# A change to a kernel

A Trainium2 kernel in raw Bass. Each change is traced through the code before it is run; then its result is given, and at the end why.

## The inputs

From the reference program:

~~~python
kernel_name = 'mk_adaln_d1_jaxref_r4_a59ed6'
~~~

The reference program's inputs, by name, type and shape:

~~~text
L0_attn_x: float32 [1, 2048, 1024]
L0_attn_A_log: float32 [1024, 16]
L0_attn_D: float32 [1024]
L0_attn_x_proj_w: float32 [64, 1024]
L0_attn_dt_proj_w: float32 [1024, 32]
L0_attn_dt_proj_b: float32 [1024]
L0_ffn_gate_w: float32 [2752, 1024]
L0_ffn_up_w: float32 [2752, 1024]
L0_ffn_down_w: float32 [1024, 2752]
L0_ffn_gate_a: float32 [16, 1024]
L0_ffn_gate_b: float32 [2752, 16]
L0_ffn_up_a: float32 [16, 1024]
L0_ffn_up_b: float32 [2752, 16]
L0_ffn_down_a: float32 [16, 2752]
L0_ffn_down_b: float32 [1024, 16]
L0_c: float32 [1, 1024]
L0_wmod: float32 [1024, 6144]
~~~

## The kernel

This version passes the check below. Parts that the changes do not touch are left out, as marked.

~~~python
from contextlib import ExitStack
import concourse.bass as bass
from concourse import mybir
ALU = mybir.AluOpType
ACT = mybir.ActivationFunctionType
F32 = mybir.dt.float32
F32R = mybir.dt.float32r
P = 128
D = 1024
ND = D // P
TOKENS = 2048
CH = [256, 320, 368, 368, 368, 368]
# ... lines 13 to 19 stand in the diff
NH = -(-HID // P)
LORA = 16
LORA_AT = HID % P
EPS = 1e-5
PAIRS = ND // 2
GROUPS = NS * PAIRS
LOG1P = [0.9999999403953552, -0.4999949336051941, 0.3331909477710724, -0.24842961132526398,
         0.19105929136276245, -0.13663087785243988, 0.07822412997484207, -0.029504142701625824,
# ... lines 28 to 31 left out
NF = len(FACTORS)
MOD_ORDER = [1, 0, 2, 3, 4, 5]
CA, SA, GA, SB, CB, GB = range(6)
MOD_COLS = 256
MOD_BLOCKS = 6 * D // MOD_COLS
MOD_SLOTS = 5
MOD_EACH = D // MOD_COLS
ROW_SLOTS = 4
PARTS = [(0, 7), (7, 14), (14, NH)]
PART_MAX = 8
UNITS = [("lora_a", 0, 0)]
for part, (k0, k1) in enumerate(PARTS):
    for j in range(k0 + (part > 0), min(k1 + 1, NH)):
        UNITS += [("gate", part, j), ("up", part, j)]
    UNITS += [("lora_down", part, 0)] + [("down", part, m) for m in range(ND)]
NU = len(UNITS)
LAST_UP = max(u for u, unit in enumerate(UNITS) if unit[0] == "up")
GU_COLS = (ND + 1) * P
TD_COLS = LORA_AT + LORA
# ... lines 51 to 57 stand in the diff
def lo_cols(u):
    kind, part, _ = UNITS[u]
    n = PARTS[part][1] - PARTS[part][0]
    return {"lora_a": ND * P, "gate": GU_COLS, "up": GU_COLS, "lora_down": n * TD_COLS, "down": n * P}[kind]
def raw_cols(u):
    return min(lo_cols(u), ND * P)
def passes(u):
    kind, part, _ = UNITS[u]
    n = PARTS[part][1] - PARTS[part][0]
    return {"lora_a": 3 * ND, "gate": 3 * ND + 1, "up": 3 * ND + 1}.get(kind, 3 * n)
LN_ORDER = [(0, 0), (0, 1), (1, 0)] + [x for c in range(1, CHUNKS) for x in ([(0, c + 1)] if c + 1 < CHUNKS else []) + [(1, c)]]
def ln_index(k, c):
    return LN_ORDER.index((k, c))
def group_id(c, n):
    return GROUPS * c + n
def state_of(c, n):
    return divmod(n, PAIRS) if c else (n % NS, n // NS)
def rows_before(c):
    return 0 if c == 0 else GROUPS + NS * (c - 1)
def row_id(c, n):
    return n if c == 0 else rows_before(c) + n // PAIRS
def row_state(k):
    return (0, k % NS) if k < GROUPS else (1 + (k - GROUPS) // NS, (k - GROUPS) % NS)
def last_group_of_row(k):
    if k < GROUPS:
        return k
    c, s = divmod(k - GROUPS, NS)
    return group_id(c + 1, PAIRS * s + PAIRS - 1)
# ... lines 86 to 92 left out
    for k, kind in enumerate(("dt", "sp", "soft", "keep")):
# ... lines 94 to 96 left out
def head(c, n):
    out = []
    for kind, i in HEAD_AT.get(n, []):
        if kind in ("sum", "sq", "rstd"):
            out.append((kind, 0, c))
        elif kind in ("cen", "norm", "aff"):
            out.append((kind, 0, c, i))
        elif kind in ("proj", "xs"):
            out.append((kind, c))
        else:
            out.append((kind, c, i))
    return out
def tail(c, n):
    return [(kind, 1, c) if kind in ("sum", "sq", "rstd") else (kind, 1, c, i) for kind, i in TAIL_AT.get(n, [])]
def weight(p):
    kind = p[0]
    if kind == "grp":
        return 3 * v_time(0) + 5.3 * CH[p[1]] / 960 + 0.3
    if kind in ("cen", "norm"):
# ... lines 116 to 118 left out
    if kind == "rstd":
        return 4 * v_time(CH[p[2]])
    return 0.1
def tail_pieces(c):
    out = []
    for n in range(LEAD):
        out += [(("grp", c + 1, n), 0)] if c + 1 < CHUNKS else [((None,), 3)]
        out += [(p, 0) for p in tail(c, n)]
    return out
def period_pieces(c):
    if c + 1 == CHUNKS:
        return []
    out = []
    for n in range(LEAD, GROUPS):
        out.append((("grp", c + 1, n), 0))
        if c + 2 < CHUNKS:
            out += [(p, 0) for p in head(c + 2, n)]
    out += tail_pieces(c + 1)
    return [(p, w or weight(p)) for p, w in out]
# ... lines 138 to 194 stand in the diff
    total, full = sum(w for _, w in pieces), sum(passes(u) for u in range(NU))
    at, done, u, ended = [[] for _ in range(NU)], 0.0, 0, passes(0)
    for piece, w in pieces:
        while u + 1 < NU and done / total * SCAN_SHARE * full >= ended:
            u += 1
            ended += passes(u)
        if piece[0] is not None:
            at[u].append(piece)
        done += w
    return at
PIECES = [pieces_at(c) for c in range(CHUNKS)]
def bank_plan():
    order = list(FIRST)
    for c in range(CHUNKS):
        for u in range(NU):
            order += PIECES[c][u] + [("unit", c, u)]
    place = {item: i for i, item in enumerate(order)}
    held = range(place["first",], place["evac", PAIRS - 1] + 1)
    def free_at(item):
        kind = item[0]
# ... lines 215 to 217 left out
        if kind in ("sum", "sq"):
            return place[("cen" if kind == "sum" else "norm", *item[1:], PAIRS - 1)]
        return place[{"proj": ("xs", *item[1:]), "dt": ("keep", *item[1:]), "row": ("rowc", *item[1:]), "col": ("late", *item[1:])}[kind]]
    bank, before, last = {}, {}, [None] * BANKS
    for i, item in enumerate(order):
        if item[0] not in ("unit", "sum", "sq", "proj", "dt", "row", "col"):
            continue
        end = free_at(item)
# ... lines 226 to 230 left out
BANK, BEFORE = bank_plan()
def build(nc, x_t, mod_w, cT, ident, x_proj, dt_proj, dt_bias, a_log, d_vec, w_la, w_gu, w_td, w_dn, out_t):
    lo_dram = nc.dram_tensor("lo_scratch", (NU, P, SLOT), F32, kind="Internal").ap()
    with ExitStack() as ctx:
        def sb(name, shape, dt=F32, to=ctx):
            return to.enter_context(nc.sbuf_tensor(name, shape, dt))
        def sem(name):
            return ctx.enter_context(nc.semaphore(name))
        y = sb("y", [P, 3, ND, TM])
        hb = sb("hb", [P, 2, ND, TM])
        dtb = sb("dtb", [P, 2, ND, TM])
        ring = sb("ring", [P, RING, 2, TM])
        c_row = sb("c_row", [P, C_SLOTS, TM])
        xs = sb("xs", [P, 2, TM], F32R)
        eb = sb("eb", [P, 2, TM])
        sqb = sb("sqb", [P, NF - 1, TM])
        seed = sb("seed", [P, TM])
        ts = sb("ts", [P, TM], F32R)
        tda = sb("tda", [P, TM])
        hid = sb("hid", [P, 2, TM])
# ... lines 251 to 257 left out
        sel = sb("sel", [P, 64], F32R)
        ones = sb("ones", [P, P])
        vec = sb("vec", [P, 4, ND])
        aneg = sb("aneg", [P, ND * NS])
        hst = sb("hst", [P, NS * ND])
        mod = sb("mod", [P, 6, ND])
        gad = sb("gad", [P, ND])
        small = sb("small", [P, 2, ND])
        consts = sb("consts", [P, 1 + NF])
        epsc = consts[:, 0:1]
        with ExitStack() as early:
            modw = sb("modw", [P, MOD_SLOTS, ND, MOD_COLS], to=early)
# ... lines 270 to 274 left out
        FP = ctx.enter_context(nc.psum_tensor("FP", [P, BANKS, 512], F32))
        SC = ctx.enter_context(nc.psum_tensor("SC", [P, 4, 512], F32))
# ... lines 277 to 281 left out
        d_kept = [sem(f"lo_stored{s}") for s in range(HI_SLOTS)]
# ... lines 283 to 287 left out
        pe_b, pe_c, pe_y, pe_unit = sem("b_ready"), sem("c_ready"), sem("y_summed"), sem("unit_done")
# ... lines 289 to 292 left out
        a_da = [sem(f"decay{a}_ready") for a in range(2)]
        a_bc, a_save = sem("c_copied"), sem("state_kept")
        a_hi, a_ts, a_th, a_hh = sem("weight_hi_ready"), sem("lora_rounded"), sem("tanh_ready"), sem("hidden_hi_ready")
        v_const, v_c, v_mod, v_modstep, v_late = sem("vector_const_ready"), sem("silu_c"), sem("mod_ready"), sem("mod_step"), sem("mod_cols_copied")
        v_prep = sem("prep_lo_ready_by_vector")
        v_cen, v_step, v_norm = sem("centered"), sem("rstd_step"), sem("normed")
        v_xs, v_soft, v_add, v_u = sem("xs_split"), sem("factor_used"), sem("dt_ready"), sem("u_ready")
        v_dbx, v_ev = sem("dbx_ready"), sem("y_evacuated")
        v_scan = [sem(f"scan{a}_done") for a in range(2)]
        v_used, v_hlo = sem("unit_used"), sem("lora_lo_ready")
        g_prep, g_lo, g_hc, g_add, g_ini = sem("prep_lo_ready"), sem("pass_lo_ready"), sem("state_c_ready"), sem("y_added"), sem("y_started")
# ... lines 304 to 310 left out
        def tile_of(t, c, i):
            return t[:, c % 2, i, 0:CH[c]]
        def bank_of(*item):
            return FP[:, BANK[item], 0:CH[item[2] if item[0] in ("sum", "sq") else item[1]]]
        def bank_free(engine, *item):
# ... lines 316 to 319 left out
            if kind == "unit":
                engine.wait_ge(v_used, user[1] * NU + user[2] + 1)
            elif kind == "sum":
                engine.wait_ge(v_cen, PAIRS * (ln_index(user[1], user[2]) + 1))
            elif kind == "sq":
                engine.wait_ge(v_norm, PAIRS * (ln_index(user[1], user[2]) + 1))
            elif kind == "proj":
                engine.wait_ge(v_xs, user[1] + 1)
            elif kind == "dt":
                engine.wait_ge(a_keep, ND * user[1] + user[2] + 1)
            elif kind == "row":
                engine.wait_ge(a_row, user[1] + 1)
            else:
                engine.wait_ge(v_late, user[1] + 1)
        def group_after(c, n):
            if n + 1 < GROUPS:
                return c, n + 1
            return (c + 1, 0) if c + 1 < CHUNKS else None
        def lo_loads(g):
            s = g % HI_SLOTS
            return len([k for k in range(s, g + 1, HI_SLOTS) if k >= NU or k not in OTF])
        def ypair(c, q):
            return y[:, c % 3, 2 * q:2 * q + 2, 0:CH[c]]
        def over_pair(bank):
            return bank.unsqueeze(1).to_broadcast([P, 2, bank.shape[1]])
# ... lines 345 to 357 stand in the diff
            else:
                engine.wait_ge(g_add, GROUPS * c)
        def ring_free(engine, c, n):
            before = group_id(c, n) - RING
            if 0 <= before < GROUPS:
                engine.wait_ge(pe_y, before + 1)
            elif before >= GROUPS:
                engine.wait_ge(g_add, before - GROUPS + 1)
# ... lines 366 to 374 left out
        def _(sp):
            def load_mod(b):
                if b >= MOD_SLOTS:
                    sp.wait_ge(pe_row, b - MOD_SLOTS + 1)
                sp.dma_start(modw[:, b % MOD_SLOTS, :, :], mod_w[b]).then_inc(d_mod[b % MOD_SLOTS], 16)
            def load_prep(i):
# ... lines 381 to 384 left out
                sp.dma_start(shaped(raw[:, i % RAW_SLOTS, 0:lo_cols(u)], src), src).then_inc(d_prep[i % RAW_SLOTS], 16)
# ... lines 386 to 456 left out
            for g in range(CHUNKS * NU):
                c, u = divmod(g, NU)
                if u == 0 and c:
                    store_out(c - 1, ND - 1)
                    if c + 2 < CHUNKS:
                        load_x(c + 2)
                if g + AHEAD_RAW < CHUNKS * NU:
# ... lines 464 to 466 left out
                if g + HI_SLOTS < CHUNKS * NU:
                    load_lo(g + HI_SLOTS)
                if u and UNITS[u - 1][:2] == ("down", len(PARTS) - 1):
                    store_out(c, UNITS[u - 1][2])
            store_out(CHUNKS - 1, ND - 1)
            for c in range(max(0, CHUNKS - 3), CHUNKS):
                sp.wait_ge(d_out[c % 3], 16 * ND * (c // 3 + 1))
        @block.tensor
        def _(pe):
            mm = nc.tensor.matmul
# ... lines 477 to 484 stand in the diff
                bank_free(pe, "col", b)
                for i in range(MOD_COLS // P):
                    last = mm(FP[:, BANK["col", b], i:i + 1], mrow[0:1, b % ROW_SLOTS, i * P:(i + 1) * P], ones[0:1, 0:1], start=True, stop=True)
                last.then_inc(pe_col, 1)
            def tile_sum(bank, of, T):
                for i in range(ND):
                    last = mm(bank, ones[:, :], of[:, i, 0:T], start=(i == 0), stop=(i == ND - 1))
                return last
            def c_bcast(k):
                c, s = row_state(k)
# ... lines 495 to 506 stand in the diff
                T = CH[0]
                pe.wait_ge(g_hc, n + 1)
                if s == 0 and q:
                    pe.wait_ge(v_ev, q)
                elif n == 0:
                    pe.wait_ge(a_keep, ND // PAIRS)
                    pe.wait_ge(v_late, 3 * MOD_EACH)
                mm(FP[:, 0, 0:2 * T].rearrange("p (a t) -> p a t", a=2), eye[:, 64:], ring[:, n % RING, :, 0:T],
                   start=(s == 0), stop=(s == NS - 1)).then_inc(pe_y, 1)
            def piece(p):
# ... lines 517 to 522 stand in the diff
                    _, k, c = p
                    if k:
                        y_summed(pe, c)
                    else:
                        pe.wait_ge(d_x[c % 3], 16 * (c // 3 + 1))
                    bank_free(pe, *p)
                    tile_sum(bank_of(*p), y[:, c % 3, :, :], CH[c]).then_inc(pe_sum, 1)
                elif kind == "sq":
                    _, k, c = p
                    pe.wait_ge(a_sq, PAIRS * (ln_index(k, c) + 1))
                    bank_free(pe, *p)
                    tile_sum(bank_of(*p), dtb[:, c % 2, :, :], CH[c]).then_inc(pe_sq, 1)
                elif kind == "proj":
                    c = p[1]
                    pe.wait_ge(a_h, PAIRS * (c + 1))
# ... lines 538 to 542 left out
                    for i in range(ND):
                        last = mm(bank_of(*p), xpw[:, i, :], tile_of(hb, c, i), start=(i == 0), stop=(i == ND - 1))
                    last.then_inc(pe_xp, 1)
                elif kind == "dt":
                    _, c, i = p
                    T = CH[c]
                    if i == 0:
                        pe.wait_ge(v_xs, c + 1)
                    bank_free(pe, *p)
                    at = slice(i * P, (i + 1) * P)
# ... lines 553 to 567 stand in the diff
                        if c == 1 and n < 2:
                            add_states(GROUPS - 2 + n)
                        k = row_id(c, n) + 1
                        if k < rows_before(CHUNKS):
                            if n % PAIRS == 0:
                                c_bcast(k)
                            elif n % PAIRS == 2:
                                b_bcast(k)
            def products(out, pairs, start=True, stop=True):
                n = len(pairs)
                for k, ((w_hi, w_lo), (x_hi, x_lo)) in enumerate(pairs):
                    for e, (w, x) in enumerate(((w_hi, x_hi), (w_hi, x_lo), (w_lo, x_hi))):
                        last = mm(out, w, x, start=(start and k == 0 and e == 0), stop=(stop and k == n - 1 and e == 2))
                return last
            def unit(c, u):
                kind, part, j = UNITS[u]
                g, T = c * NU + u, CH[c]
                s, bank = g % HI_SLOTS, BANK["unit", c, u]
# ... lines 586 to 588 left out
                if c == 0 and u in OTF:
                    pe.wait_ge(g_lo, OTF.index(u) + 1)
# ... lines 591 to 593 left out
                if kind == "lora_a":
                    pe.wait_ge(g_h2, PAIRS * (c + 1))
                if kind in ("lora_a", "gate", "up"):
                    out = FP[:, bank, 0:T]
                    last = products(out, [((hi[:, k * P:(k + 1) * P], lo[:, k * P:(k + 1) * P]), (xhi[:, k, 0:T], xlo[:, k, 0:T]))
                                          for k in range(ND)], stop=(kind == "lora_a"))
                    if kind != "lora_a":
                        if j == 0:
                            pe.wait_ge(v_used, c * NU + 1)
                        last = mm(out, lo[:, ND * P:], ts[:, 0:T], start=False, stop=True)
                else:
# ... lines 605 to 613 left out
                    last = products(out, pairs[-1:], start=False)
                last.then_inc(pe_unit, 1)
            pe.wait_ge(v_const, 1)
            pe.wait_ge(v_c, 2)
            for p in FIRST:
                piece(p)
            for c in range(CHUNKS):
# ... lines 621 to 625 left out
        def _(act):
            A = nc.scalar.activation
            def decay(c, n):
                s, q = state_of(c, n)
                g = group_id(c, n)
                if c == 0 and s == 0:
                    act.wait_ge(a_keep, 2 * q + 2)
                elif c and n == 0:
# ... lines 634 to 648 stand in the diff
                for a in range(2):
                    act.wait_ge(v_scan[a], group_id(c, n) + 1)
                A(hst[:, s * ND + 2 * q:s * ND + 2 * q + 2], ring[:, n % RING, :, T - 1], ACT.Copy).then_inc(a_save, 1)
            def hi_part(u, s, r):
                w = raw_cols(u)
                hi = A(whi[:, s, 0:w], raw[:, r, 0:w], ACT.Copy)
                if UNITS[u][0] in ("gate", "up"):
                    hi = A(whi[64:128, s, w:], raw[64:128, r, w:], ACT.Copy)
                return hi
            def prep_hi(i):
                act.wait_ge(d_prep[i % RAW_SLOTS], 16 * (i // RAW_SLOTS + 1))
                if i >= HI_SLOTS:
                    prep_ready(act, i - HI_SLOTS)
                hi_part(PREP[i], i % HI_SLOTS, i % RAW_SLOTS).then_inc(a_prep, 1)
            def piece(p):
                kind = p[0]
                if kind == "consts":
                    act.wait_ge(d_const, N_CONST)
                    A(aneg[:, :], aneg[:, :], ACT.Exp).then_inc(a_const, 1)
                    A(dhi[:, :], dtw, ACT.Copy).then_inc(a_const, 1)
                    A(sel[:, :], eye[:, 0:64], ACT.Copy).then_inc(a_const, 1)
                elif kind == "rowc":
# ... lines 671 to 674 left out
                    A(mrow[0:1, b % ROW_SLOTS, :], FP[0:1, BANK["row", b], 0:MOD_COLS], ACT.Copy).then_inc(a_row, 1)
                elif kind == "prep":
                    prep_hi(p[1])
                elif kind == "cen":
                    _, k, c, q = p
# ... lines 680 to 683 left out
                elif kind == "rstd":
                    _, k, c = p
                    li, row = ln_index(k, c), seed[:, 0:CH[c]]
# ... lines 687 to 689 left out
                    A(row, bank_of("sq", k, c), ACT.Ln, scale=1.0 / D, bias=epsc).then_inc(a_ln, 1)
                    act.wait_ge(a_ln, li + 1)
                    A(row, row, ACT.Exp, scale=-0.5).then_inc(a_rs, 1)
                elif kind == "aff":
                    _, k, c, q = p
                    act.wait_ge(v_norm, PAIRS * ln_index(k, c) + q + 1)
                    if k == 0:
                        if c == 0 and q == 0:
                            act.wait_ge(v_mod, 1)
                        for i in (2 * q, 2 * q + 1):
                            last = A(tile_of(hb, c, i), tile_of(hb, c, i), ACT.Identity, scale=modc(CA, i), bias=modc(SA, i))
                        last.then_inc(a_h, 1)
                    else:
# ... lines 703 to 707 left out
                        for i in (2 * q, 2 * q + 1):
                            A(xhi[:, i, 0:CH[c]], tile_of(hb, c, i), ACT.Identity, scale=modc(CB, i), bias=modc(SB, i))
                            last = A(tile_of(hb, c, i), tile_of(hb, c, i), ACT.Identity, scale=modc(CB, i), bias=modc(SB, i))
                        last.then_inc(a_h2, 1)
                elif kind == "ini":
                    _, c, q = p
                    if c == 0 and q == 0:
                        act.wait_ge(v_mod, 2)
                    act.wait_ge(a_h, PAIRS * c + q + 1)
                    if c:
                        act.wait_ge(v_add, ND * c)
# ... lines 719 to 725 stand in the diff
                    act.wait_ge(pe_xp, c + 1)
                    if c >= 2:
                        act.wait_ge(pe_c, rows_before(c - 1))
                        act.wait_ge(pe_dt, ND * (c - 1))
                    A(xs[:, c % 2, 0:CH[c]], bank_of("proj", c), ACT.Copy).then_inc(a_xs, 1)
                elif kind == "sp":
                    _, c, i = p
                    T, t = CH[c], ND * c + i
                    bank, e = bank_of("dt", c, i), eb[:, t % 2, 0:T]
                    act.wait_ge(pe_dt, t + 1)
                    act.wait_ge(pe_sq, ln_index(0, c) + 1)
                    if t >= 2:
                        act.wait_ge(v_soft, NF * (t - 2) + 1)
                    A(e, bank, ACT.Abs, bias=vec[:, 0, i:i + 1])
                    A(tile_of(dtb, c, i), bank, ACT.Relu, bias=vec[:, 0, i:i + 1]).then_inc(a_part, 1)
                    act.wait_ge(a_part, t + 1)
# ... lines 742 to 748 stand in the diff
                            act.wait_ge(v_soft, NF * (t - 1) + f + 1)
                        A(sqb[:, f - 1, 0:T], e, ACT.Square, scale=RS, bias=consts[:, 1 + f:2 + f]).then_inc(a_fac, 1)
                elif kind == "keep":
                    _, c, i = p
                    t = ND * c + i
                    act.wait_ge(v_u, t + 1)
                    A(tile_of(dtb, c, i), bank_of("dt", c, i), ACT.Copy).then_inc(a_keep, 1)
# ... lines 756 to 770 stand in the diff
                act.wait_ge(d_raw[r], 16 * (g // RAW_SLOTS + 1))
                if g >= HI_SLOTS:
                    act.wait_ge(pe_unit, g - HI_SLOTS + 1)
                else:
                    preps_done(act)
                if c == 0 and u in OTF:
                    hi_part(u, s, r).then_inc(a_hi, 1)
                else:
                    A(whi[:, s, 0:w], raw[:, r, 0:w], ACT.Copy).then_inc(a_hi, 1)
            def before(c, u):
                kind, part, j = UNITS[u]
                g, T = c * NU + u, CH[c]
                if kind == "lora_a":
                    act.wait_ge(pe_unit, g + 1)
                    A(ts[:, 0:T], FP[:, BANK["unit", c, u], 0:T], ACT.Copy).then_inc(a_ts, 1)
                elif kind == "gate":
# ... lines 787 to 789 left out
                    A(hid[:, j % 2, 0:T], FP[:, BANK["unit", c, u], 0:T], ACT.Tanh, scale=0.5).then_inc(a_th, 1)
            def after(c, u):
                kind, part, j = UNITS[u]
                g, T = c * NU + u, CH[c]
                if kind == "up":
                    act.wait_ge(v_used, g + 1)
                    A(hhi[:, j % PART_MAX, 0:T], hid[:, j % 2, 0:T], ACT.Copy).then_inc(a_hh, 1)
                elif kind == "lora_down" and part == len(PARTS) - 1:
                    act.wait_ge(v_used, g + 1)
                    at = slice(LORA_AT, LORA_AT + LORA)
                    A(hhi[at, (NH - 1) % PART_MAX, 0:T], hid[at, NH % 2, 0:T], ACT.Copy).then_inc(a_hh, 1)
# ... lines 801 to 807 left out
            for c in range(CHUNKS):
                for u in range(NU):
                    g = c * NU + u
                    last = UNITS[(g - 1) % NU][0] if g else None
# ... lines 812 to 824 left out
        def _(dve):
            V = nc.vector
            def dbx(c, n):
                T = CH[c]
# ... lines 829 to 837 left out
            def mod_vectors(n):
# ... lines 839 to 848 left out
                dve.wait_ge(v_late, MOD_EACH * (2, 3, 6)[n])
                if n == 0:
                    then(V.tensor_scalar(mod[:, CA, :], mod[:, CA, :], 1.0, None, ALU.add))
                    V.tensor_scalar(aneg[:, :], aneg[:, :], -1.0, None, ALU.mult).then_inc(v_mod, 1)
                elif n == 1:
                    then(away_from_zero(mod[:, GA, :]))
                    V.tensor_tensor(gad[:, :], mod[:, GA, :], vec[:, 1, :], ALU.mult).then_inc(v_mod, 1)
                else:
                    then(V.tensor_scalar(mod[:, CB, :], mod[:, CB, :], 1.0, None, ALU.add))
                    away_from_zero(mod[:, GB, :]).then_inc(v_mod, 1)
                dve.wait_ge(v_mod, n + 1)
            def piece(p):
                kind = p[0]
                if kind == "mod":
                    mod_vectors(p[1])
                elif kind == "consts":
                    dve.wait_ge(a_const, 3)
                    V.tensor_tensor(dlo[:, :], dtw, dhi[:, :].bitcast(F32), ALU.subtract).then_inc(v_const, 1)
                elif kind == "late":
                    b = p[1]
                    n, part = divmod(b, MOD_EACH)
                    w = MOD_COLS // P
                    dve.wait_ge(pe_col, b + 1)
# ... lines 872 to 878 stand in the diff
                            dve.wait_ge(d_kept[s], 16 * (i // HI_SLOTS))
                        V.tensor_tensor(wlo[:, s, 0:w], raw[:, i % RAW_SLOTS, 0:w], whi[:, s, 0:w].bitcast(F32), ALU.subtract).then_inc(v_prep, 1)
                elif kind == "cen":
                    _, k, c, q = p
                    if q == 0:
                        dve.wait_ge(pe_sum, ln_index(k, c) + 1)
                        if k == 0 and c >= 2:
                            dve.wait_ge(g_h2, PAIRS * (c - 1))
                    V.scalar_tensor_tensor(out=pair_of(hb, c, q), in0=over_pair(bank_of("sum", k, c)), scalar=-1.0 / D,
                                           in1=ypair(c, q), op0=ALU.mult, op1=ALU.add).then_inc(v_cen, 1)
                elif kind == "rstd":
                    _, k, c = p
                    li = ln_index(k, c)
                    bank, row = bank_of("sq", k, c), seed[:, 0:CH[c]]
                    dve.wait_ge(a_rs, li + 1)
                    V.tensor_scalar(bank, bank, 1.0 / D, EPS, ALU.mult, ALU.add).then_inc(v_step, 1)
                    dve.wait_ge(v_step, 4 * li + 1)
                    V.scalar_tensor_tensor(out=bank, in0=bank, scalar=-0.5, in1=row, op0=ALU.mult, op1=ALU.mult).then_inc(v_step, 1)
                    dve.wait_ge(v_step, 4 * li + 2)
                    V.tensor_tensor(bank, bank, row, ALU.mult).then_inc(v_step, 1)
                    dve.wait_ge(v_step, 4 * li + 3)
                    V.scalar_tensor_tensor(out=bank, in0=bank, scalar=1.5, in1=row, op0=ALU.add, op1=ALU.mult).then_inc(v_step, 1)
                    dve.wait_ge(v_step, 4 * li + 4)
                elif kind == "norm":
                    _, k, c, q = p
                    V.tensor_tensor(pair_of(hb, c, q), pair_of(hb, c, q), over_pair(bank_of("sq", k, c)), ALU.mult).then_inc(v_norm, 1)
                elif kind == "xs":
                    c = p[1]
                    T = CH[c]
                    dve.wait_ge(a_xs, c + 1)
                    V.tensor_tensor(xs[64:128, c % 2, 0:T], FP[64:128, BANK["proj", c], 0:T], xs[64:128, c % 2, 0:T].bitcast(F32), ALU.subtract).then_inc(v_xs, 1)
                elif kind == "soft":
                    _, c, i = p
# ... lines 912 to 914 left out
                    V.scalar_tensor_tensor(out=bank, in0=bank, scalar=FACTORS[0][1], in1=eb[:, t % 2, 0:T], op0=ALU.add, op1=ALU.mult).then_inc(v_soft, 1)
                    for f in range(1, NF):
                        dve.wait_ge(a_fac, NF * t + f + 1)
                        dve.wait_ge(v_soft, NF * t + f)
                        V.scalar_tensor_tensor(out=bank, in0=sqb[:, f - 1, 0:T], scalar=FACTORS[f][1], in1=bank, op0=ALU.add, op1=ALU.mult).then_inc(v_soft, 1)
                    dve.wait_ge(v_soft, NF * (t + 1))
                    V.tensor_tensor(bank, bank, tile_of(dtb, c, i), ALU.add).then_inc(v_add, 1)
                    dve.wait_ge(v_add, t + 1)
                    dve.wait_ge(a_ini, PAIRS * c + i // 2 + 1)
                    V.scalar_tensor_tensor(out=tile_of(hb, c, i), in0=bank, scalar=modc(GA, i), in1=tile_of(hb, c, i),
                                           op0=ALU.mult, op1=ALU.mult).then_inc(v_u, 1)
                elif kind == "first":
                    dbx(0, 0)
                elif kind == "grp":
                    _, c, n = p
                    T = CH[c]
                    s, q = state_of(c, n)
                    g = group_id(c, n)
                    if group_after(c, n):
                        dbx(*group_after(c, n))
                    dve.wait_ge(v_dbx, g + 1)
                    if c and q == 0:
                        dve.wait_ge(a_save, 3 * NS + s + 1 if c == 1 else group_id(c - 1, n) + PAIRS)
                    for a in range(2):
# ... lines 939 to 945 stand in the diff
                    dve.wait_ge(pe_y, NS * (q + 1))
                    dve.wait_ge(g_ini, PAIRS)
                    V.tensor_tensor(ypair(0, q), FP[:, 0, 0:2 * T].rearrange("p (a t) -> p a t", a=2), ypair(0, q), ALU.add).then_inc(v_ev, 1)
            def used(c, u):
                kind, part, j = UNITS[u]
                g, T = c * NU + u, CH[c]
                bank = FP[:, BANK["unit", c, u], 0:T]
                h = hid[:, j % 2, 0:T]
                dve.wait_ge(pe_unit, g + 1)
                if kind == "lora_a":
                    dve.wait_ge(a_ts, c + 1)
                    V.tensor_tensor(ts[32:64, 0:T], FP[32:64, BANK["unit", c, u], 0:T], ts[32:64, 0:T].bitcast(F32), ALU.subtract)
                    V.tensor_tensor(ts[96:128, 0:T], FP[96:128, BANK["unit", c, u], 0:T], ts[96:128, 0:T].bitcast(F32), ALU.subtract).then_inc(v_used, 1)
                elif kind == "gate":
                    dve.wait_ge(a_th, c * NH + j + 1)
                    V.scalar_tensor_tensor(out=h, in0=h, scalar=1.0, in1=bank, op0=ALU.add, op1=ALU.mult).then_inc(v_used, 1)
                elif kind == "up":
                    dve.wait_ge(v_used, g)
                    V.scalar_tensor_tensor(out=h, in0=h, scalar=0.5, in1=bank, op0=ALU.mult, op1=ALU.mult).then_inc(v_used, 1)
                elif kind == "lora_down":
                    at = slice(LORA_AT, LORA_AT + LORA)
                    of = FP[at, BANK["unit", c, u], 0:T]
                    if part == 0:
                        V.tensor_copy(tda[at, 0:T], of).then_inc(v_used, 1)
                    else:
                        dve.wait_ge(v_used, c * NU + unit_at("lora_down", part - 1, 0) + 1)
                        if part < len(PARTS) - 1:
                            V.tensor_tensor(tda[at, 0:T], of, tda[at, 0:T], ALU.add).then_inc(v_used, 1)
# ... lines 974 to 981 left out
            def lora_low(c):
                T = CH[c]
                dve.wait_ge(a_hh, (c + 1) * (NH + 1))
                at, k = slice(LORA_AT, LORA_AT + LORA), (NH - 1) % PART_MAX
# ... lines 986 to 998 left out
            V.tensor_scalar(vec[:, 3, :], small[:, 0, :], 0.5, None, ALU.mult).then_inc(v_c, 1)
# ... lines 1000 to 1002 left out
            for c in range(CHUNKS):
                for u in range(NU):
                    g = c * NU + u
                    last = UNITS[(g - 1) % NU][0]
                    if last == "up":
                        used(*divmod(g - 2, NU))
                    if g and last != "gate":
# ... lines 1010 to 1014 left out
            used(CHUNKS - 1, NU - 1)
        @block.gpsimd
        def _(pool):
            G = nc.gpsimd
            def add(c, n):
                q = n % PAIRS
                pool.wait_ge(g_hc, group_id(c, n) + 1)
                if n < PAIRS:
                    pool.wait_ge(g_ini, PAIRS * c + q + 1)
                else:
                    pool.wait_ge(g_add, GROUPS * (c - 1) + n - PAIRS + 1)
                G.tensor_tensor(ypair(c, q), ypair(c, q), ring[:, n % RING, :, 0:CH[c]], ALU.add).then_inc(g_add, 1)
            def piece(p):
# ... lines 1028 to 1042 stand in the diff
                    G.tensor_tensor(pair(xlo, q, CH[c]), pair_of(hb, c, q), pair(xhi, q, CH[c]).bitcast(F32), ALU.subtract).then_inc(g_h2, 1)
                elif kind == "grp":
                    _, c, n = p
                    k = row_id(c, n)
                    buf = ring[:, n % RING, :, 0:CH[c]]
                    if group_id(c, n) > GROUPS:
# ... lines 1049 to 1055 stand in the diff
                s, w = u % HI_SLOTS, lo_cols(u)
                pool.wait_ge(a_hi, u + 1)
                if u >= HI_SLOTS:
                    pool.wait_ge(pe_unit, u - HI_SLOTS + 1)
                    if u - HI_SLOTS in OTF:
                        pool.wait_ge(d_kept_late, 16 * (OTF.index(u - HI_SLOTS) + 1))
                else:
                    pool.wait_ge(d_kept[s], 16 * len(range(s, NPREP, HI_SLOTS)))
                G.tensor_tensor(wlo[:, s, 0:w], raw[:, u % RAW_SLOTS, 0:w], whi[:, s, 0:w].bitcast(F32), ALU.subtract).then_inc(g_lo, 1)
            def after(c, u):
                kind, part, j = UNITS[u]
                T = CH[c]
                if kind == "up":
                    pool.wait_ge(a_hh, c * (NH + 1) + j + 1)
                    k = j % PART_MAX
                    G.tensor_tensor(hlo[:, k, 0:T], hid[:, j % 2, 0:T], hhi[:, k, 0:T].bitcast(F32), ALU.subtract).then_inc(g_hlo, 1)
            for p in FIRST:
                piece(p)
            for c in range(CHUNKS):
# ... lines 1075 to 1082 left out
def layout(L0_attn_x, L0_attn_A_log, L0_attn_D, L0_attn_x_proj_w, L0_attn_dt_proj_w, L0_attn_dt_proj_b,
# ... lines 1084 to 1100 left out
    for n, (w, b) in enumerate(((L0_ffn_gate_w, L0_ffn_gate_b), (L0_ffn_up_w, L0_ffn_up_b))):
# ... lines 1102 to 1105 left out
        for r in range(4):
            at = r * 2 * LORA + n * LORA
# ... lines 1108 to 1133 left out
~~~

## The check

Each version is built for the chip and then run in the instruction-level simulator with its race detector on. The run must end, and the outputs must be finite and agree with the reference within bounds. A version can fail by a data race, a semaphore race, a deadlock, NaN or inf, wrong values, a read of memory that it has not written, or a refusal by the build. The simulator fills memory that was never written with NaN and refuses most reads of bytes that still belong to an earlier tile.

## Change 1, to the kernel above

~~~diff
--- before.py
+++ after.py
@@ -13,7 +13,7 @@
 CHUNKS = len(CH)
 AT = [sum(CH[:c]) for c in range(CHUNKS)]
 TM = max(CH)
-assert sum(CH) == TOKENS
+assert sum(CH) == TOKENS and 2 * CH[0] <= 512
 NS = 16
 RANK = 32
 HID = 2752
@@ -51,7 +51,7 @@
 SLOT = GU_COLS
 RAW_SLOTS, HI_SLOTS, BANKS = 3, 3, 4
 AHEAD_HI, AHEAD_RAW = 2, 4
-RING, C_SLOTS = 4, 3
+RING, C_SLOTS, C_FIRST = 4, 3, 4
 BC0, BC1, DA0, DA1 = range(4)
 def unit_at(*unit):
     return UNITS.index(unit)
@@ -138,57 +138,59 @@
 OTF = [u for u in range(NU) if u % HI_SLOTS == 1]
 PREP = [u for u in range(NU) if u not in OTF]
 NPREP = len(PREP)
-PREP_EARLY = 4
+PREP_BEFORE = 14
+PREP_V = [i for i in range(PREP_BEFORE) if i % 2]
 def first_pieces():
-    a = MOD_EACH
-    out = [("sum", 0, 0), ("row", 0), ("lmod", 5)] + [("cen", 0, 0, q) for q in range(PAIRS)]
+    a, preps = MOD_EACH, iter(range(PREP_BEFORE))
+    def prep(n=1):
+        return [("prep", i) for i, _ in zip(preps, range(n))]
+    def row(b):
+        return [("row", b), ("row2", b)]
+    out = [("sum", 0, 0)] + row(0) + [("lmod", 5)] + [("cen", 0, 0, q) for q in range(PAIRS)]
     for b in range(1, 2 * a):
-        out += [("rowc", b - 1), ("row", b), ("lmod", b + 5)] if b + 5 < 3 * a else [("rowc", b - 1), ("row", b)]
+        out += [("rowc", b - 1)] + row(b) + ([("lmod", b + 5)] if b + 5 < 3 * a else []) + prep(1 if b > 1 else 0)
         out += [("col", b - 1), ("late", b - 1)]
-        out += {1: [("consts",), ("sq", 0, 0)], 3: [("rstd", 0, 0)]}.get(b, [])
-    out += [("rowc", 2 * a - 1), ("col", 2 * a - 1), ("late", 2 * a - 1), ("mod", 0), ("lprep",)]
+        out += {1: [("consts",), ("sq", 0, 0), ("lprep",)], 3: [("rstd", 0, 0)]}.get(b, [])
+        out += {4: [("norm", 0, 0, q) for q in range(PAIRS)]}.get(b, [])
+    out += [("rowc", 2 * a - 1), ("col", 2 * a - 1)] + row(2 * a) + [("late", 2 * a - 1), ("mod", 0)]
     for q in range(PAIRS):
-        out += [("norm", 0, 0, q), ("aff", 0, 0, q)]
-    out += [("proj", 0), ("row", 2 * a), ("xs", 0), ("lx", 1)]
-    for b in range(2 * a, 3 * a):
-        out += [("rowc", b), ("dt", 0, 0) if b == 2 * a else (None,)]
-        out += [("row", b + 1)] if b + 1 < 3 * a else []
-        out += [("col", b), ("late", b)]
-    out += [("mod", 1)] + [("ini", 0, q) for q in range(PAIRS)] + [("sp", 0, 0), ("dt", 0, 1)]
+        out += [("aff", 0, 0, q)]
+    out += [("rowc", 2 * a), ("proj", 0)] + row(2 * a + 1) + prep() + [("xs", 0), ("lx", 1), ("col", 2 * a), ("late", 2 * a)]
+    out += [("dt", 0, 0), ("dt", 0, 1), ("rowc", 2 * a + 1)] + row(2 * a + 2) + [("col", 2 * a + 1), ("late", 2 * a + 1), ("sp", 0, 0)]
+    out += [("rowc", 2 * a + 2)] + row(2 * a + 3) + [("col", 2 * a + 2), ("late", 2 * a + 2)] + prep()
+    out += [("rowc", 2 * a + 3), ("col", 2 * a + 3), ("late", 2 * a + 3), ("mod", 1), ("ini", 0, 0)]
     out += [("soft", 0, 0), ("sp", 0, 1), ("keep", 0, 0), ("soft", 0, 1), ("keep", 0, 1), ("first",)]
     at = {}
-    for i in range(2, ND):
+    for i, n in zip(range(2, ND), (0, 3, 6, 9, 12, 15)):
         for k, kind in zip((0, 1, 3, 4), ("dt", "sp", "soft", "keep")):
-            at.setdefault(2 * (i - 2) + k, []).append((kind, 0, i))
+            at.setdefault(n + k, []).append((kind, 0, i))
+        if i % 2 == 0:
+            at[n].append(("ini", 0, i // 2))
     for j, b in enumerate(range(3 * a, 6 * a)):
-        for k, kind in enumerate(("row", "rowc", "col", "late")):
-            at.setdefault(18 + 3 * j + k, []).append((kind, b))
-        at.setdefault(3 * j if j < MOD_SLOTS else 19 + 3 * (j - MOD_SLOTS), []).append(("lmod", b))
-    at.setdefault(22 + 3 * (3 * a - 1), []).append(("mod", 2))
+        for k, kind in enumerate(("row", "row2", "rowc", "col", "late")):
+            at.setdefault(5 + 4 * j + max(0, k - (k > 1)), []).append((kind, b))
+        at.setdefault(j if j < MOD_SLOTS else 7 + 4 * (j - MOD_SLOTS), []).append(("lmod", b))
+    at.setdefault(5 + 4 * (3 * a), []).append(("mod", 2))
     at.setdefault(30, []).append(("lx", 2))
+    last, done = 62, PREP_BEFORE
+    out += prep(PREP_BEFORE)
     for n in range(GROUPS):
         out.append(("grp", 0, n))
         out += at.get(n, [])
-        out += head(1, n)
+        out += head(1, n - 3)
         if n % NS == 2 and n > NS:
             out.append(("evac", n // NS - 1))
+        while done < NPREP and done - PREP_BEFORE < (NPREP - PREP_BEFORE) * (n + 1) / last:
+            out.append(("prep", done))
+            done += 1
+    assert done == NPREP
     for n in range(LEAD):
         out += [("grp", 1, n)]
         if n == 1:
             out += [("evac", PAIRS - 1)]
         out += tail(0, n)
-    return [p for p in out if p[0] is not None]
-def with_preps(pieces):
-    begin, end = pieces.index(("aff", 0, 0, 3)), pieces.index(("sum", 1, 0))
-    out, i = [], 0
-    for at, p in enumerate(pieces):
-        out.append(p)
-        while i < NPREP * (at - begin) // (end - begin) and i < NPREP:
-            out.append(("prep", i))
-            i += 1
-    assert i == NPREP
     return out
-FIRST = with_preps(first_pieces())
+FIRST = first_pieces()
 SCAN_SHARE = 0.985
 def pieces_at(c):
     pieces = period_pieces(c)
@@ -345,13 +347,27 @@
         def modc(which, i):
             return mod[:, which, i:i + 1]
         def prep_ready(engine, i):
-            if i < PREP_EARLY:
-                engine.wait_ge(v_prep, i + 1)
+            by_vector = len([k for k in PREP_V if k <= i])
+            if i in PREP_V:
+                engine.wait_ge(v_prep, by_vector)
             else:
-                engine.wait_ge(g_prep, i - PREP_EARLY + 1)
+                engine.wait_ge(g_prep, i + 1 - by_vector)
         def preps_done(engine):
-            engine.wait_ge(v_prep, PREP_EARLY)
-            engine.wait_ge(g_prep, NPREP - PREP_EARLY)
+            engine.wait_ge(v_prep, len(PREP_V))
+            engine.wait_ge(g_prep, NPREP - len(PREP_V))
+        def decays(c, n, a):
+            if c == 0:
+                return SC[:, DA0 + n % 2, a * CH[0]:(a + 1) * CH[0]]
+            return SC[:, DA0 + a, 0:CH[c]]
+        def c_bank(k):
+            c, _ = row_state(k)
+            at = 0 if c else CH[0]
+            return SC[:, BC0 + k % 2, at:at + CH[c]]
+        def c_of(k):
+            c, _ = row_state(k)
+            if c == 0:
+                return c_row[:, :, :].rearrange("p s t -> p (s t)")[:, k % C_FIRST * CH[0]:(k % C_FIRST + 1) * CH[0]]
+            return c_row[:, (k - GROUPS) % C_SLOTS, 0:CH[c]]
         def y_summed(engine, c):
             if c == 0:
                 engine.wait_ge(v_ev, PAIRS)
@@ -477,8 +493,11 @@
             def mod_row(b):
                 pe.wait_ge(d_mod[b % MOD_SLOTS], (b // MOD_SLOTS + 1) * 16)
                 bank_free(pe, "row", b)
-                for k in range(ND):
-                    last = mm(FP[0:1, BANK["row", b], 0:MOD_COLS], vec[:, 3, k:k + 1], modw[:, b % MOD_SLOTS, k, :], start=(k == 0), stop=(k == ND - 1))
+                for k in range(ND // 2):
+                    mm(FP[0:1, BANK["row", b], 0:MOD_COLS], vec[:, 3, k:k + 1], modw[:, b % MOD_SLOTS, k, :], start=(k == 0), stop=False)
+            def mod_row_rest(b):
+                for k in range(ND // 2, ND):
+                    last = mm(FP[0:1, BANK["row", b], 0:MOD_COLS], vec[:, 3, k:k + 1], modw[:, b % MOD_SLOTS, k, :], start=False, stop=(k == ND - 1))
                 last.then_inc(pe_row, 1)
             def mod_cols(b):
                 pe.wait_ge(a_row, b + 1)
@@ -495,12 +514,19 @@
                 at = RANK + NS + s
                 pe.wait_ge(v_xs, c + 1)
                 if k >= 2:
-                    pe.wait_ge(v_dbx, last_group_of_row(k - 2) + 1)
-                mm(SC[:, BC0 + k % 2, 0:CH[c]], sel[:, at:at + 1].to_broadcast([P, P]), xs[:, c % 2, 0:CH[c]], start=True, stop=True).then_inc(pe_c, 1)
+                    pe.wait_ge(a_bc, k - 1)
+                    if c:
+                        pe.wait_ge(v_dbx, last_group_of_row(k - 2) + 1)
+                mm(c_bank(k), sel[:, at:at + 1].to_broadcast([P, P]), xs[:, c % 2, 0:CH[c]], start=True, stop=True).then_inc(pe_c, 1)
             def b_bcast(k):
                 c, s = row_state(k)
                 at = RANK + s
-                pe.wait_ge(a_bc, k + 1)
+                if c:
+                    pe.wait_ge(a_bc, k + 1)
+                else:
+                    pe.wait_ge(v_xs, 1)
+                    if k >= 2:
+                        pe.wait_ge(v_dbx, k - 1)
                 mm(SC[:, BC0 + k % 2, 0:CH[c]], sel[:, at:at + 1].to_broadcast([P, P]), xs[:, c % 2, 0:CH[c]], start=True, stop=True).then_inc(pe_b, 1)
             def add_states(n):
                 q, s = divmod(n, NS)
@@ -517,6 +543,8 @@
                 kind = p[0]
                 if kind == "row":
                     mod_row(p[1])
+                elif kind == "row2":
+                    mod_row_rest(p[1])
                 elif kind == "col":
                     mod_cols(p[1])
                 elif kind == "sum":
@@ -553,15 +581,19 @@
                     mm(bank_of(*p), dhi[:, at], xs[:, c % 2, 0:T], start=True, stop=False)
                     mm(bank_of(*p), dlo[:, at], xs[:, c % 2, 0:T], start=False, stop=True).then_inc(pe_dt, 1)
                 elif kind == "first":
-                    c_bcast(0)
-                    b_bcast(0)
-                    c_bcast(1)
+                    for k in range(2):
+                        b_bcast(k)
+                        c_bcast(k)
                 elif kind == "grp":
                     _, c, n = p
                     if c == 0:
-                        b_bcast(n + 1)
-                        if n + 2 <= GROUPS:
+                        if n + 2 < GROUPS:
+                            b_bcast(n + 2)
                             c_bcast(n + 2)
+                        elif n + 2 == GROUPS:
+                            c_bcast(GROUPS)
+                        else:
+                            b_bcast(GROUPS)
                         if n >= 2:
                             add_states(n - 2)
                     else:
@@ -634,15 +666,23 @@
                     act.wait_ge(a_keep, ND * (c + 1))
                 for a in range(2):
                     i = 2 * q + a
-                    if g:
+                    if c == 0 and n >= 2:
+                        act.wait_ge(v_scan[a], n - 1)
+                    elif c == 1 and n == 0:
+                        act.wait_ge(v_scan[0], GROUPS - 1 + a)
+                        act.wait_ge(v_scan[1], GROUPS - 1 + a)
+                    elif c:
                         act.wait_ge(v_scan[a], g)
-                    A(SC[:, DA0 + a, 0:CH[c]], tile_of(dtb, c, i), ACT.Exp, scale=aneg[:, i * NS + s:i * NS + s + 1]).then_inc(a_da[a], 1)
+                    A(decays(c, n, a), tile_of(dtb, c, i), ACT.Exp, scale=aneg[:, i * NS + s:i * NS + s + 1]).then_inc(a_da[a], 1)
             def copy_c(k):
-                T = CH[row_state(k)[0]]
                 act.wait_ge(pe_c, k + 1)
-                if k >= C_SLOTS:
+                if k >= GROUPS + C_SLOTS:
                     act.wait_ge(g_hc, last_group_of_row(k - C_SLOTS) + 1)
-                A(c_row[:, k % C_SLOTS, 0:T], SC[:, BC0 + k % 2, 0:T], ACT.Copy).then_inc(a_bc, 1)
+                elif k >= GROUPS:
+                    act.wait_ge(g_hc, k - 2)
+                elif k >= C_FIRST:
+                    act.wait_ge(g_hc, k - C_FIRST + 1)
+                A(c_of(k), c_bank(k), ACT.Copy).then_inc(a_bc, 1)
             def keep_state(c, n):
                 T = CH[c]
                 s, q = state_of(c, n)
@@ -719,7 +759,7 @@
                     if c + q:
                         act.wait_ge(g_ini, PAIRS * c + q)
                     for a in range(2):
-                        last = A(sqb[:, a, 0:CH[c]], tile_of(hb, c, 2 * q + a), ACT.Identity, scale=gad[:, 2 * q + a:2 * q + a + 1])
+                        last = A((sqb if c else hid)[:, a, 0:CH[c]], tile_of(hb, c, 2 * q + a), ACT.Identity, scale=gad[:, 2 * q + a:2 * q + a + 1])
                     last.then_inc(a_ini, 1)
                 elif kind == "xs":
                     c = p[1]
@@ -742,7 +782,7 @@
                     A(e, e, ACT.Exp, scale=-1.0).then_inc(a_sp, 1)
                     act.wait_ge(a_sp, t + 1)
                     A(bank, e, ACT.Square, scale=RS, bias=consts[:, 1:2]).then_inc(a_fac, 1)
-                    if i == 0:
+                    if c and i == 0:
                         act.wait_ge(g_ini, PAIRS * (c + 1))
                     for f in range(1, NF):
                         if t:
@@ -756,15 +796,25 @@
                 elif kind == "first":
                     copy_c(0)
                     decay(0, 0)
+                    decay(0, 1)
                 elif kind == "grp":
                     _, c, n = p
                     if c == 0:
-                        copy_c(n + 1)
-                    elif n % PAIRS == 1 and row_id(c, n) + 1 < rows_before(CHUNKS):
-                        copy_c(row_id(c, n) + 1)
-                    if group_after(c, n):
-                        decay(*group_after(c, n))
-                    keep_state(c, n)
+                        if n + 2 < GROUPS:
+                            decay(0, n + 2)
+                        elif n + 2 > GROUPS:
+                            decay(1, 0)
+                        keep_state(0, n)
+                        if n + 1 < GROUPS:
+                            copy_c(n + 1)
+                        if n + 2 == GROUPS:
+                            copy_c(GROUPS)
+                    else:
+                        if n % PAIRS == 1 and row_id(c, n) + 1 < rows_before(CHUNKS):
+                            copy_c(row_id(c, n) + 1)
+                        if group_after(c, n):
+                            decay(*group_after(c, n))
+                        keep_state(c, n)
             def split_hi(g):
                 c, u = divmod(g, NU)
                 s, r, w = g % HI_SLOTS, g % RAW_SLOTS, raw_cols(u)
@@ -872,7 +922,7 @@
                     V.tensor_copy(mod[:, n, part * w:part * w + w], FP[:, BANK["col", b], 0:w]).then_inc(v_late, 1)
                 elif kind == "prep":
                     i = p[1]
-                    if i < PREP_EARLY:
+                    if i in PREP_V:
                         s, w = i % HI_SLOTS, lo_cols(PREP[i])
                         dve.wait_ge(a_prep, i + 1)
                         if i >= HI_SLOTS:
@@ -939,7 +989,7 @@
                         i = 2 * q + a
                         buf = ring[:, n % RING, a, 0:T]
                         dve.wait_ge(a_da[a], g + 1)
-                        V.tensor_tensor_scan(buf, SC[:, DA0 + a, 0:T], buf, hst[:, s * ND + i:s * ND + i + 1] if c else 0.0,
+                        V.tensor_tensor_scan(buf, decays(c, n, a), buf, hst[:, s * ND + i:s * ND + i + 1] if c else 0.0,
                                              ALU.mult, ALU.add).then_inc(v_scan[a], 1)
                 elif kind == "evac":
                     q, T = p[1], CH[0]
@@ -1028,15 +1078,16 @@
                 kind = p[0]
                 if kind == "prep":
                     i = p[1]
-                    if i >= PREP_EARLY:
+                    if i not in PREP_V:
                         s, w = i % HI_SLOTS, lo_cols(PREP[i])
                         pool.wait_ge(a_prep, i + 1)
-                        pool.wait_ge(d_kept[s], 16 * (i // HI_SLOTS))
+                        if i >= HI_SLOTS:
+                            pool.wait_ge(d_kept[s], 16 * (i // HI_SLOTS))
                         G.tensor_tensor(wlo[:, s, 0:w], raw[:, i % RAW_SLOTS, 0:w], whi[:, s, 0:w].bitcast(F32), ALU.subtract).then_inc(g_prep, 1)
                 elif kind == "ini":
                     _, c, q = p
                     pool.wait_ge(a_ini, PAIRS * c + q + 1)
-                    G.tensor_tensor(ypair(c, q), ypair(c, q), sqb[:, 0:2, 0:CH[c]], ALU.add).then_inc(g_ini, 1)
+                    G.tensor_tensor(ypair(c, q), ypair(c, q), (sqb if c else hid)[:, 0:2, 0:CH[c]], ALU.add).then_inc(g_ini, 1)
                 elif kind == "aff" and p[1] == 1:
                     _, _, c, q = p
                     pool.wait_ge(a_h2, PAIRS * c + q + 1)
@@ -1049,7 +1100,7 @@
                         add(*divmod(group_id(c, n) - 1, GROUPS))
                     pool.wait_ge(a_bc, k + 1)
                     pool.wait_ge(a_save, group_id(c, n) + 1)
-                    G.tensor_tensor(buf, buf, over_pair(c_row[:, k % C_SLOTS, 0:CH[c]]), ALU.mult).then_inc(g_hc, 1)
+                    G.tensor_tensor(buf, buf, over_pair(c_of(k)), ALU.mult).then_inc(g_hc, 1)
                     if not group_after(c, n):
                         add(c, n)
             def lo_in_pass(u):
~~~

### Trace

1. Hunks in order.
- Assert `2 * CH[0] <= 512`; new `C_FIRST = 4`.
- `PREP_BEFORE = 14`, `PREP_V` (odd preps below 14); `first_pieces` reordered, `row` split into `row`/`row2`, `with_preps` removed.
- `prep_ready`/`preps_done` recounted over `v_prep`, `g_prep`; helpers `decays`, `c_bank`, `c_of` added.
- Tensor: `mod_row` halves; `c_bcast`, `b_bcast` waits; `first` and `grp` order.
- Scalar: `decay` waits and target, `copy_c` waits, `ini` into `hid`, `g_ini` wait, `first`/`grp` order.
- Vector: prep selection, scan operand.
- GpSimd: prep selection, guarded `d_kept` wait, `ini` source, `c_of(k)`.

2. Sizes. NS=16, PAIRS=4, GROUPS=64, CH[0]=256. Two 256-column fp32 halves are 2048 bytes, exactly one bank. `c_of` in chunk 0 uses 4×256=1024 of 3×368=1104 floats. Both fit, and operands keep legal shapes.

3. Split row. `row` starts with `start=(k == 0)` and `row2` finishes without a start. In group lists the offsets are 0,1,1,2,3, so for b=12 `row` is at n=5, `row2` and `rowc` at 6, `col` at 7, `late` at 8; the next row is at 9. A start elsewhere in between clears bits only in its own bank. The bank plan holds the row's bank from `row` to `rowc`. The last `late` is at 5+44+3=52 and `mod 2` at 53. Closed.

4. Preps. For i=13, `PREP_V` = 1,3,..,13 gives `by_vector`=7, so `v_prep >= 7`. For i=12 it is 6, so `g_prep >= 7`: preps 0,2,..,12 are seven. For i=14, 15-7=8. The counts are right. For i below 3 the removed wait was for 0. The SP store lines are left out; nothing printed contradicts them.

5. `hid` as the ini buffer. Scalar writes both planes, GpSimd reads them after `a_ini`, and the next ini waits `g_ini` 4c+q. `sp` no longer waits for `g_ini` in chunk 0, and `sqb` is no longer touched by ini there, so that removal is covered. Gate units write `hid` after FIRST, where `evac` has waited for `g_ini` 4 and later scalar waits on scans follow. `ini(0,1)` is placed at n=0, `soft(0,2)` at n=3. Closed.

6. C rows across the boundary. k=64 writes floats 0:320, over slots of k=60 and 61, waiting `g_hc >= 62`: groups 0..61 done. k=65 writes 368:688, over slots of 61 and 62, waiting 63. k=66 writes 736:1056, over slots of 62 and 63, waiting 64. Within chunk 0, k=4 waits `g_hc >= 1`. All byte-safe.

7. Decays across the boundary. Group n reuses group n-2's bank: `v_scan[a] >= n-1` means group n-2 is scanned. `decay(1,0)` a=0 waits 63 on both semaphores (bank DA0, last user group 62), and a=1 waits 64 on both (bank DA1, last user 63). Bytes are safe.

8. Do the two halves of one decay bank collide between engines? In group 0 `A(decays(0,0,0))` writes SC bank DA0 columns 0:256 and increments `a_da[0]`; the very next Activation writes columns 256:512 of the same bank. Vector's scan a=0 waits only `a_da[a] >= g+1` for a=0, then reads bank DA0 on all 128 partitions. Nothing orders it after the second Exp. Formerly the two went to DA0 and DA1, separate banks. The Trainium skill's PSUM page says two engines on one bank and quadrant at once collide, even at disjoint columns, and the accesses must be guarded by bank. Could a later wait hide it? Scan a=0 has `v_dbx`, `a_da[0]` and, for c>0, `a_save`; none covers `a_da[1]`. In steady state scalar runs up to two groups ahead, which makes an actual overlap less likely, but it does not order the pair: `a_da[0] = 1` can arrive while Exp a=1 runs.

9. B and C share a bank too. `b_bcast(k)` increments `pe_b`, then `c_bcast(k)` writes columns 256:512 of the same bank. `c_bcast(0)` has no wait after `v_xs`. The body of `dbx` is left out and is unchanged; in the old order B was the last write to its bank, so its wait need not include `pe_c`. That pair rests on an unseen line.

10. Does `b_bcast(k)` meet the copy of C(k-2)? At group 0 the tensor engine runs `b_bcast(2)`: waits `v_xs` 1 and `v_dbx >= 1`, then writes bank BC0 columns 0:256. `copy_c(0)` reads BC0 columns 256:512 after `pe_c >= 1`. The wait `a_bc >= 1` is in `c_bcast(2)`, after `b_bcast(2)`. For a middle trip n=20, `b_bcast(22)` waits `v_dbx >= 21`; `copy_c(20)` comes after `keep_state(0,19)`, which waits `v_scan >= 20`, and on Vector `dbx(0,20)` precedes scan 19. So the wait is satisfied before the copy can even start. The preceding `c_bcast(21)` proves only `a_bc >= 20`, copies 0..19. Tensor write and scalar read of one bank are therefore unordered, and this one is likely to overlap in time.

11. Deadlock check. `c_bcast(n+2)` needs `copy_c(n)`, issued in scalar group n-1 after scan n-1; that scan needs `dbx(n-1)` and decay n-1, both issued earlier. `b_bcast(64)` at n=63 waits `a_bc >= 65`, and `copy_c(64)` comes in scalar group 62 after `c_bcast(64)` of tensor group 62. No cycle appears.

12. Weighing. Byte ranges, counts and boundaries hold, so values would be right in a byte-only view. What stays open is sharing a bank between engines with disjoint columns, in steps 8 and 10, with no semaphore across the pair. A check that includes PSUM bank conflicts should report this early in chunk 0. The residual doubt is whether it flags disjoint columns of one bank.

Verdict before the run: it fails with a data race (chance of passing: 36 in 100).

### Result

The version deadlocked.

~~~text
DeadlockException: Deadlock detected!
simulate(): machine quiescent with 16 timeline(s) still parked — deadlock:
  Core 0: ACT waits for SP, SP waits for DVE, DVE waits for ACT.
  Core 0: ACT is stuck at I-15607 (EventSemaphore, just before kernel.py:694): prep_loaded0 (Sem113) is 16 and must be >= 32. SP I-81 (DMACopy, kernel.py:401) would add 16, but comes 3 instructions after I-75, where SP is stuck; 11 more instructions would add to it.
  Core 0: SP is stuck at I-75 (DMACopy, kernel.py:401): prep_lo_ready_by_vector (Sem163) is 0 and must be >= 1. DVE I-22272 (TensorTensor, kernel.py:930) would add 1, but DVE is stuck at it; 6 more instructions would add to it.
  Core 0: DVE is stuck at I-22272 (TensorTensor, kernel.py:930): prep_hi_ready (Sem138) is 1 and must be >= 2. ACT I-15609 (Activation, kernel.py:696) would add 1, but comes 2 instructions after I-15607, where ACT is stuck; 39 more instructions would add to it.
  Core 0: PL is stuck at I-27797 (TensorTensor, kernel.py:1090): h_times_d_ready
~~~

## Trying a fix

ACT wants prep_loaded0 at 32 while prep_hi_ready is 1. In `prep_hi(i)` that wait belongs to i=3, so only one prep came before it. `zip(preps, range(n))` draws from `preps` before it finds `range(n)` exhausted, and drops the index drawn. At b=1 `prep(0)` loses 0; at b=2 `prep(1)` gives 1 and loses 2; next comes 3. After prep 1 the Activation count is 1, but DVE's prep 1 needs `i + 1` = 2, so v_prep stays 0. SP wants v_prep 1, likely before it reloads a raw slot in left-out lines, and its slot 0 load comes later. The repair must supply preps 0 to 13 in order, each once. Swapping the arguments of this one `zip` does so for every call. The other new `zip` calls take no shared iterator.

~~~diff
--- before.py
+++ after.py
@@ -144,5 +144,5 @@
     a, preps = MOD_EACH, iter(range(PREP_BEFORE))
     def prep(n=1):
-        return [("prep", i) for i, _ in zip(preps, range(n))]
+        return [("prep", i) for _, i in zip(range(n), preps)]
     def row(b):
         return [("row", b), ("row2", b)]
~~~

With `range(n)` first, an exhausted count stops `zip` before it touches `preps`. Six preps come in the row loop, two after it and six from `prep(PREP_BEFORE)`: 14, and the groups supply the rest from 14. The counts of `prep_ready` then match. The risk is what the deadlock hid: the shared banks of decays and of B and C, with no wait across disjoint columns, which a bank-wide race check would report, and waits in left-out lines. Chance of passing: 64 in 100.

The patched version failed with a data race.

~~~text
PsumBankConflict: PSUM bank conflict (core 0): DVE READ(SC) and the earlier PE WRITE(SC) both use PSUM bank 4, partitions 0-31, and nothing orders them: the earlier instruction is PE instruction #150 and engine DVE is only synchronized with PE instructions through #149. Two engines may not access one 2048-byte PSUM bank within the same 32-partition quadrant at the same time, reads included and whether or not their bytes overlap (here partitions 0-127 on PE and 0-127 on DVE): the bank is one single-ported RAM per partition and the hardware does not arbitrate. On trn2 the NEFF runs to completion and NRT reports TRAINIUM_NC_ERROR_TYPE_PSUM_COLLISION (NRT_EXEC_COMPLETED_WITH_ERR, code 1004), a colliding read can return corrupted data and a colliding Activation or DVE write is mostly dropped; measured for every pairing of a PE write, an Activation read or write and a DVE read or write in one block, clean across quadrants and across banks. Order the two with a semaphore wait, or put them on different banks. (neuron-cc's scheduler fences such pairs, in a pass concourse does not run; Tile se
~~~

### A second try, on top of the first

The deadlock is gone: the first cause was right. A fault that it hid now shows, the one that steps 8 to 10 suspected. The message is cut at its end. Bank 4 is likely SC's first, BC0. The unordered pair is a Vector read and PE #150, so likely `dbx` of B against `c_bcast(0)`, which `c_bank` puts into other columns of B's bank. Disjoint columns count as a conflict. For chunk 0 each bank needs one order: B and C written, `dbx` read, C copied, next B written. Decays need the same: both Exp, then both scans, then the next Exp; `decay` for a=0 now waits only `v_scan[0]`, while scan a=1 may still read that bank. Waits at these five accesses keep the shared layout and the two-group lead.

~~~diff
--- before.py
+++ after.py
@@ -528,4 +528,5 @@
                     if k >= 2:
                         pe.wait_ge(v_dbx, k - 1)
+                        pe.wait_ge(a_bc, k - 1)
                 mm(SC[:, BC0 + k % 2, 0:CH[c]], sel[:, at:at + 1].to_broadcast([P, P]), xs[:, c % 2, 0:CH[c]], start=True, stop=True).then_inc(pe_b, 1)
             def add_states(n):
@@ -668,5 +669,6 @@
                     i = 2 * q + a
                     if c == 0 and n >= 2:
-                        act.wait_ge(v_scan[a], n - 1)
+                        act.wait_ge(v_scan[0], n - 1)
+                        act.wait_ge(v_scan[1], n - 1)
                     elif c == 1 and n == 0:
                         act.wait_ge(v_scan[0], GROUPS - 1 + a)
@@ -677,4 +679,6 @@
             def copy_c(k):
                 act.wait_ge(pe_c, k + 1)
+                if k < GROUPS:
+                    act.wait_ge(v_dbx, k + 1)
                 if k >= GROUPS + C_SLOTS:
                     act.wait_ge(g_hc, last_group_of_row(k - C_SLOTS) + 1)
@@ -877,4 +881,6 @@
             def dbx(c, n):
                 T = CH[c]
+                if c == 0:
+                    dve.wait_ge(pe_c, n + 1)
                 s, q = state_of(c, n)
                 k = row_id(c, n)
@@ -990,4 +996,6 @@
                         buf = ring[:, n % RING, a, 0:T]
                         dve.wait_ge(a_da[a], g + 1)
+                        if c == 0:
+                            dve.wait_ge(a_da[1], g + 1)
                         V.tensor_tensor_scan(buf, decays(c, n, a), buf, hst[:, s * ND + i:s * ND + i + 1] if c else 0.0,
                                              ALU.mult, ALU.add).then_inc(v_scan[a], 1)
~~~

Every new wait names work issued earlier. `copy_c(k)` follows scan k-1, which Vector issues after `dbx(0, k)`; `b_bcast(k)` needs only the `a_bc` count that `c_bcast(k)` already awaited; both Exp of group n precede its scans. So no cycle should arise. At the boundary, rows 64 and 65 and `decay(1, 0)` already wait for the last users of their banks. Left-out lines and the reordered chunk 0 in SBUF remain the risk. Chance of passing: 77 in 100.

The patched version passed the check.

The pass confirms both cures. The patched version was not run on a chip. Each shared bank keeps its layout, and the waits now order its users. No run tested a hunk of the second try alone. "`copy_c(k)` follows scan k-1" is false for k=0, which only the new `v_dbx` wait orders. `c_bcast`'s own chunk 0 `a_bc` wait is now spare. "likely `dbx`" guesses at left-out lines.

## Why change 1 failed

Order: position-based counts need every prep issued once and in order. This follows from Python's `zip` semantics and waits such as `i + 1`. `with_preps` kept it before with one plain counter. A chip would hang too (not run).

Banks: two engines on one bank and quadrant need an order, even at disjoint columns, by the Trainium skill's PSUM page. Before, `b_bcast` followed C's copy and each decay half had its own bank.

The trace in hindsight. Step 4 went wrong. It wrote "The counts are right" after checking `PREP_V` and the `v_prep` and `g_prep` counts of `prep_ready` against indices 12, 13 and 14, but never ran `prep()` to list the pieces it emits. `assert done == NPREP` could not catch this, since `done` starts at `PREP_BEFORE`. Step 11 looked for a cycle only among the broadcasts and decays, and step 12's "counts ... hold" repeats the error. The predicted data race came second, behind the deadlock.

The second run settled step 12's doubt: disjoint columns of one bank are flagged. The reported engines, Vector reading and tensor writing, fit the pair that step 9 left open. Steps 8 and 10 name sharing that the printed waits left unordered; no run reported those pairs by themselves. Step 7 missed that `decay` for a=0 waits only `v_scan[0]` while the other half of the bank may still be scanned. The patched version orders all of these with waits.

To carry over. When a change deals work out of a shared iterator and waits count on every item in order, list the emitted items by hand, including the call with zero items. In `zip`, an iterator placed before the bounding range loses one item per call while it has any left. When a change packs two buffers into one PSUM bank, recheck every pair of engines by bank and quadrant, not by bytes.
